# A change to a kernel

A Trainium2 kernel in Tile. Each change is traced through the code before it is run; then its result is given, and at the end why.

## The inputs

The reference program's inputs, by name, type and shape:

~~~text
x: float32 [2, 2048, 512]
cond_512: float32 [2, 256]
itok_BxS_0_999: int32 [2, 2048]
itok_BxS_0_4: int32 [2, 2048]
cond_64: float32 [2, 64]
fside_Bx32_0: float32 [2, 32]
mask_BxS_ik0: int32 [2, 2048]
L0_cond_weight: float32 [512, 512]
L0_cond_bias: float32 [512]
L0_cond_affine_w: float32 [512, 256]
L0_cond_affine_b: float32 [512]
L0_attn_alpha: float32 [1, 1, 512]
L0_attn_fc_w: float32 [512, 512]
L0_attn_fc_b: float32 [512]
L0_attn_fc_r_w: float32 [512, 512]
L0_attn_fc_r_b: float32 [512]
L0_attn_fc_i_w: float32 [512, 512]
L0_attn_fc_i_b: float32 [512]
L0_attn_fc_gate_w: float32 [512, 512]
L0_attn_fc_gate_b: float32 [512]
L0_attn_norm_w: float32 [512]
L0_attn_norm2_w: float32 [512]
L0_attn_mlp_gate_w: float32 [1536, 512]
L0_attn_mlp_gate_b: float32 [1536]
L0_attn_mlp_fc_w: float32 [1536, 512]
L0_attn_mlp_fc_b: float32 [1536]
L0_attn_out_w: float32 [512, 1536]
L0_attn_out_b: float32 [512]
L0_cond2_pw_g: float32 [500, 512]
L0_cond2_pw_b: float32 [500, 512]
L0_cond2_cp_g: float32 [5, 512]
L0_cond2_cp_b: float32 [5, 512]
L0_cond2_tm_g: float32 [5, 512]
L0_cond2_tm_b: float32 [5, 512]
L0_cond2_ms_g: float32 [3, 512]
L0_cond2_ms_b: float32 [3, 512]
L0_cond2_mem_W1: float32 [256, 512]
L0_cond2_mem_b1: float32 [512]
L0_cond2_mem_W2: float32 [512, 512]
L0_cond2_mem_b2: float32 [512]
L0_cond2_mem_g: float32 [512]
L0_cond2_mem_be: float32 [512]
L0_cond2_noi_W1: float32 [64, 512]
L0_cond2_noi_b1: float32 [512]
L0_cond2_noi_W2: float32 [512, 512]
L0_cond2_noi_b2: float32 [512]
L0_cond2_noi_g: float32 [512]
L0_cond2_noi_be: float32 [512]
L0_cond2_res_W1: float32 [32, 512]
L0_cond2_res_b1: float32 [512]
L0_cond2_res_W2: float32 [512, 512]
L0_cond2_res_b2: float32 [512]
L0_cond2_res_g: float32 [512]
L0_cond2_res_be: float32 [512]
L0_cond2_int_W1: float32 [3072, 512]
L0_cond2_int_b1: float32 [512]
L0_cond2_int_W2: float32 [512, 512]
L0_cond2_int_b2: float32 [512]
L0_cond2_int_g: float32 [512]
L0_cond2_int_be: float32 [512]
L0_cond2_aw: float32 [6]
L0_ffn_rhs: float32 [512, 512]
~~~

## The kernel

This version passes the check below. Parts that the changes do not touch are left out, as marked.

~~~python
from contextlib import ExitStack
import concourse.bass as bass
import concourse.tile as tile
from concourse import mybir
from concourse.bass import ts
from concourse.masks import make_identity
from concourse._compat import with_exitstack
FP = mybir.dt.float32
BF = mybir.dt.bfloat16
AF = mybir.ActivationFunctionType
ALU = mybir.AluOpType
AX = mybir.AxisListType
PSUM = bass.MemoryType.PSUM
DRAM = bass.MemoryType.DRAM
P = 128
B, L, D, F = 2, 2048, 512, 1536
C = D // P
FC = F // P
T = 512
J = T // P
NB = B * L // T
PER_B = L // T
NT = B * L // P
S = 2 * T
NS = B * L // S
PER_S = L // S
MAGIC = 12582912.0
_VECS = [
# ... lines 29 to 34 left out
_COL = {}
# ... lines 36 to 40 left out
NCOL = _n + 14
@with_exitstack
def adaln_attn_ffn(ctx: ExitStack, tc: tile.TileContext, a: dict, out: bass.AP):
    nc = tc.nc
    const = ctx.enter_context(tc.tile_pool(name="const", bufs=1))
    dram = ctx.enter_context(tc.tile_pool(name="dram", bufs=1, space=DRAM))
    small = ctx.enter_context(tc.tile_pool(name="small", bufs=2))
    def load_w(t, src):
        nc.sync.dma_start(t, src.rearrange("(c p) o -> p c o", p=P))
    cols = const.tile([P, NCOL], FP, name="cols")
    nc.sync.dma_start(cols, a["cols"])
    def col(name, k=0, n=1):
        at = _COL[name] + k
        return cols[:, at : at + n]
    scratch = [dram.tile([P, C, T], FP, tag=f"x2_{i}", name=f"x2_{i}") for i in range(NB)]
    y_d = [dram.tile([P, C, S], FP, tag=f"y_d{s}", name=f"y_d{s}") for s in range(NS)]
    h_d = [dram.tile([P, C, S], FP, tag=f"h_d{s}", name=f"h_d{s}") for s in range(NS)]
    hs_d = [dram.tile([P, C, S], FP, tag=f"hs_d{s}", name=f"hs_d{s}") for s in range(NS)]
    r2_d = [dram.tile([1, S], FP, tag=f"r2_d{s}", name=f"r2_d{s}") for s in range(NS)]
    pp_d = [dram.tile([P, 4, FC // 2, T], FP, tag=f"pp_d{s}", name=f"pp_d{s}") for s in range(NS)]
    cb = const.tile([P, C, B], FP, name="cb")
    vs = [const.tile([P, C, B], FP, name=f"v_{m}") for m in range(3)]
    hv = [const.tile([P, C, B], FP, name=f"hv_{m}") for m in range(3)]
    styles = const.tile([P, C, B], FP, name="styles")
    dcoef = const.tile([P, C, B], FP, name="dcoef")
    kal = const.tile([P, C], FP, name="kal")
    wsm = const.tile([P, 6], FP, name="wsm")
    def refine(r, v, t):
        nc.vector.scalar_tensor_tensor(t, r, -0.5, v, ALU.mult, ALU.mult)
        nc.vector.tensor_mul(t, t, r)
        nc.vector.scalar_tensor_tensor(r, t, 1.5, r, ALU.add, ALU.mult)
    ph1 = ctx.enter_context(ExitStack())
    wR = ph1.enter_context(tc.tile_pool(name="wR", bufs=7, side="right", reuse_waits="tile"))
    mm_ps = ph1.enter_context(tc.tile_pool(name="mm_ps", bufs=8, space=PSUM))
    def mm(name):
        return mm_ps.tile([P, T], FP, tag="mm", name=name)
    def weight(name):
        return wR.tile([P, 7, 2, 2 * P], FP, tag="w", name=name)
    def part(w, *shape):
        n, m = shape
        return w.rearrange("p a b c -> p (a b c)")[:, : n * m].rearrange("p (n m) -> p n m", m=m)
    def combine(w):
        nc.gpsimd.tensor_add(w[:, 4], w[:, 2], w[:, 3])
        nc.gpsimd.tensor_sub(w[:, 5], w[:, 4], w[:, 0])
        nc.gpsimd.tensor_sub(w[:, 2], w[:, 0], w[:, 2])
        nc.gpsimd.tensor_sub(w[:, 6], w[:, 1], w[:, 5])
    def by_chunks(w):
        return w.rearrange("(c p) o -> p c o", p=P)
    def product(ps, ws, slot, xs, u, first, last):
        n = 2 * len(ws)
        for k in range(n):
            nc.tensor.matmul(
                ps, ws[k // 2][:, slot, k % 2, ts(u, P)], xs[k],
                start=(first and k == 0), stop=(last and k == n - 1), skip_group_check=True,
            )
    def paired(ws, xs, name, tap, out11, out12, out21, out22, then=None):
        U = (0, 1)
        pa = [mm(f"{name}_a{u}") for u in U]
        k1, k2, k3 = {}, {}, {}
        X = xs(0)
# ... lines 101 to 103 left out
        pb = [mm(f"{name}_b{u}") for u in U]
        X = xs(1)
# ... lines 106 to 108 left out
        X = xs(2)
# ... lines 110 to 115 left out
        X = xs(3)
        for u in U:
            product(pd[u], ws, 4, X, u, True, False)
        X = xs(4)
# ... lines 120 to 123 left out
        X = xs(5)
# ... lines 125 to 127 left out
        X = xs(6)
# ... lines 129 to 132 left out
    actp = act.enter_context(tc.tile_pool(name="actp", bufs=2))
    tp = act.enter_context(tc.tile_pool(name="tp", bufs=6))
    def halves(name):
        return actp.tile([P, C, S], FP, tag="B", name=name)
    def operands(Bt, name):
        t1, t2, t4 = (
            actp.tile([P, 2, T], FP, tag=f"T{k}", name=f"{name}_{k}", bufs=1) for k in (1, 2, 4)
        )
        b11, b12 = Bt[:, 0:2, 0:T], Bt[:, 0:2, T:S]
        b21, b22 = Bt[:, 2:4, 0:T], Bt[:, 2:4, T:S]
        nc.vector.tensor_sub(t1, b12, b11)
        nc.vector.tensor_sub(t2, b22, t1)
        nc.vector.tensor_sub(b12, b22, b12)
        nc.vector.tensor_sub(t4, b21, t2)
        of = (b11, b21, t2, t1, b12, t4, b22)
        return lambda i: [of[i][:, k, :] for k in range(2)]
    def keep(u, ps, n):
        t = tp.tile([P, T], FP, tag="k", name=f"k{n}")
        nc.scalar.copy(t, ps)
        return t
    def row(name):
        return tp.tile([P, S], FP, tag="row", name=name, bufs=12)
    a_, b_ = slice(0, T), slice(T, S)
    def load_x(s):
        b, t0 = divmod(s, PER_S)
        t = halves(f"x_{s}")
        nc.sync.dma_start(t, by_chunks(a["xT"][b])[:, :, ts(t0, S)])
        return t
# ... lines 161 to 166 left out
    ident = const.tile([P, P], FP, name="ident")
    make_identity(nc, ident)
    identb = const.tile([P, P], BF, name="identb")
    nc.vector.tensor_copy(identb, ident)
    ones = const.tile([P, P], FP, name="ones")
    nc.vector.memset(ones, 1.0)
    one = ones[:, 0:1]
    epsc = const.tile([P, 1], FP, name="epsc")
    nc.vector.memset(epsc, 1e-6)
    ps = mm("ps_styles")
# ... lines 177 to 187 left out
    st2 = small.tile([P, C, B], FP, name="st2")
    nc.vector.tensor_mul(st2, styles, styles)
    wsq = []
    for c in range(C):
        t = tp.tile([P, T], FP, tag="k", name=f"wsq_{c}")
        nc.scalar.activation(t, condT[:, c, :], AF.Square)
        wsq.append(t)
    ps = mm("ps_dcoef")
# ... lines 196 to 202 left out
    dv = small.tile([P, 2, C * B], FP, name="dv")
# ... lines 204 to 221 left out
    sa = small.tile([P, 5, C], FP, name="sa")
# ... lines 223 to 237 left out
    smx = small.tile([P, 2], FP, name="smx")
# ... lines 239 to 244 left out
    def squares(tot, y):
        t = row("sq")
        nc.scalar.activation(t, y, AF.Square)
        if tot is not None:
            nc.vector.tensor_add(t, tot, t)
        return t
# ... lines 251 to 253 left out
        for k, half in enumerate((a_, b_)):
# ... lines 255 to 260 left out
        for ps, half in zip(pss, (a_, b_)):
# ... lines 262 to 268 left out
    def then():
        while rest:
            rest.pop(0)()
    def cond(s):
        b = s // PER_S
        xs = operands(x_first if s == 0 else load_x(s), f"xT_{s}")
        y = {}
        def at(o):
            if o not in y:
                y[o] = row(f"y_{s}_{o}")
            return y[o]
        def tap(u, ps, n):
            o = u if n < 3 else u + 2
            t = tp.tile([P, T], FP, tag="k", name=f"k{n}")
            nc.scalar.activation(
                t, ps, AF.Identity, scale=dcoef[:, o, b : b + 1], bias=col("L0_cond_bias", o)
            )
            return t
        def clip(o):
            nc.vector.tensor_scalar(y[o], y[o], 256.0, -256.0, ALU.min, ALU.max)
            nc.sync.dma_start(y_d[s][:, o, :], y[o])
        def put(o, half):
            def f(u, ps, kept):
                nc.vector.scalar_tensor_tensor(
                    at(u + o)[:, half], ps, dcoef[:, u + o, b : b + 1], kept, ALU.mult, ALU.add
                )
                if o == 0 and half is b_:
                    clip(u)
            return f
        def out21(u, ps):
            nc.scalar.activation(
                y[u + 2][:, a_], ps, AF.Identity, scale=dcoef[:, u + 2, b : b + 1],
                bias=col("L0_cond_bias", u + 2),
            )
            clip(u + 2)
# ... lines 304 to 307 left out
        def norm():
            r = inv_rms(tot, f"rms1_{s}")
            for c in range(C):
                nc.vector.scalar_tensor_tensor(
                    y[c], y[c], col("L0_attn_norm_w", c), r, ALU.mult, ALU.mult
                )
                nc.sync.dma_start(h_d[s][:, c, :], y[c])
        rest.append(norm)
        return xs
    w_rec = []
    def load_rec(o, behind):
        w = weight(f"w_rec_{o}")
        nc.vector.tensor_copy(w[0:1, 0:4, 0, 0:2 * P:P], behind)
        for u, (n1, n2) in enumerate((("w_r", "w_i"), ("w_fc", "w_g"))):
            for k, n in ((0, n1), (2, n2)):
                nc.sync.dma_start(
                    w[:, k : k + 2, :, ts(u, P)],
                    a[n].rearrange("(h c p) o -> p h c o", h=2, p=P)[:, :, :, ts(o, P)],
                )
        combine(w)
        w_rec.append(w)
    def recur(s, last):
        Bt = halves(f"h_{s}")
        nc.sync.dma_start(Bt, h_d[s])
        xs = operands(Bt, f"hT_{s}")
        new = small.tile([P, C], FP, tag="carry", name=f"carry_{s}")
        tot = None
        for o in range(C):
            y = row(f"yr_{s}_{o}")
            nc.sync.dma_start(y, y_d[s][:, o, :])
            r, i, f, g = (row(f"{n}_{s}_{o}") for n in "rifg")
            first, second = (r, f), (i, g)
            bias1 = (None, "L0_attn_fc_b")
            def out1(half):
                def put(u, ps, kept):
                    if u == 0:
                        nc.vector.tensor_add(r[:, half], ps, kept)
                    else:
                        nc.vector.scalar_tensor_tensor(
                            f[:, half], ps, col("L0_attn_fc_b", o), kept, ALU.add, ALU.add
                        )
                return put
            def out21(u, ps):
                if u == 0:
                    nc.scalar.activation(
                        i[:, a_], ps, AF.Sigmoid, bias=col("L0_attn_fc_i_b", o)
                    )
                else:
                    nc.scalar.activation(
                        g[:, a_], ps, AF.Gelu, bias=col("L0_attn_fc_gate_b", o)
                    )
            def out22(u, ps, kept):
                nc.vector.tensor_add((i, g)[u][:, b_], ps, kept)
            paired(
                [w_rec[o]], xs, f"rec_{s}_{o}", keep, out1(a_), out1(b_), out21, out22,
                then if o == 1 or s == 0 else None,
            )
            nc.scalar.activation(i[:, b_], i[:, b_], AF.Sigmoid, bias=col("L0_attn_fc_i_b", o))
            nc.scalar.activation(r, r, AF.Sigmoid, bias=col("L0_attn_fc_r_b", o))
            nc.scalar.activation(r, r, AF.Exp, scale=kal[:, o : o + 1])
            nc.vector.tensor_scalar(r, r, 1.0, None, ALU.min)
            nc.vector.tensor_mul(i, f, i)
            nc.scalar.activation(f, r, AF.Square)
            nc.scalar.activation(f, f, AF.Sqrt, scale=-1.0, bias=one)
            nc.vector.tensor_mul(i, f, i)
            nc.vector.tensor_tensor_scan(
                f, r, i, 0.0 if s % PER_S == 0 else last[:, o : o + 1], ALU.mult, ALU.add
            )
            nc.vector.tensor_copy(new[:, o : o + 1], f[:, S - 1 : S])
            nc.scalar.activation(g[:, b_], g[:, b_], AF.Gelu, bias=col("L0_attn_fc_gate_b", o))
            nc.vector.tensor_mul(g, f, g)
            nc.vector.tensor_add(y, y, g)
            nc.sync.dma_start(hs_d[s][:, o, :], y)
            tot = squares(tot, y)
        def norm():
            r = inv_rms(tot, f"rms2_{s}")
            nc.sync.dma_start(r2_d[s], r[0:1, :])
        rest.append(norm)
        return new
    w_up = [None] * (FC // 2)
    def load_up(p):
        w = weight(f"w_up_{p}")
        for u in range(2):
            for k, n in ((0, "w_mg"), (2, "w_mf")):
                nc.sync.dma_start(
                    w[:, k : k + 2, :, ts(u, P)],
                    a[n].rearrange("(h c p) f -> p h c f", h=2, p=P)[
                        :, :, :, ts(p + u * (FC // 2), P)
                    ],
                )
        combine(w)
        w_up[p] = w
    def up(s):
        Bt = halves(f"h2_{s}")
        nc.sync.dma_start(Bt, hs_d[s])
        r = row(f"r2_{s}")
        nc.sync.dma_start(r, r2_d[s].partition_broadcast(P))
        for c in range(C):
            nc.vector.scalar_tensor_tensor(
                Bt[:, c, :], Bt[:, c, :], col("L0_attn_norm2_w", c), r, ALU.mult, ALU.mult
            )
        xs = operands(Bt, f"h2T_{s}")
        for p in range(FC // 2):
            fs = (p, p + FC // 2)
            gate = [row(f"gate_{s}_{f}") for f in fs]
            prod = [row(f"prod_{s}_{f}") for f in fs]
            def out1(half):
                def put(u, ps, kept):
                    nc.vector.tensor_add(gate[u][:, half], ps, kept)
                    nc.scalar.activation(
                        gate[u][:, half], gate[u][:, half], AF.Gelu,
                        bias=col("L0_attn_mlp_gate_b", fs[u]),
                    )
                    if half is b_:
                        t = prod[u][:, b_]
                        nc.vector.tensor_mul(t, t, gate[u][:, b_])
                        nc.sync.dma_start(
                            pp_d[s][:, 2 * u : 2 * u + 2, p, :],
                            prod[u].rearrange("p (h t) -> p h t", h=2),
                        )
                return put
            def out21(u, ps):
                nc.vector.scalar_tensor_tensor(
                    prod[u][:, a_], ps, col("L0_attn_mlp_fc_b", fs[u]), gate[u][:, a_],
                    ALU.add, ALU.mult,
                )
            def out22(u, ps, kept):
                nc.vector.scalar_tensor_tensor(
                    prod[u][:, b_], ps, col("L0_attn_mlp_fc_b", fs[u]), kept, ALU.add, ALU.add
                )
            paired(
                [w_up[p]], xs, f"up_{s}_{p}", keep, out1(a_), out1(b_), out21, out22,
                then if p == 1 else None,
            )
    w_dn = []
    def load_dn(g):
        w = weight(f"w_dn_{g}")
        src = a["w_mo"].rearrange("(h c p) o -> p h c o", h=2, p=P)[:, :, 2 * g : 2 * g + 2, :]
        for k, o in ((0, 0), (2, D // 2)):
            for h in range(2):
                nc.sync.dma_start(w[:, k + h], src[:, h, :, o : o + D // 2])
        combine(w)
        w_dn.append(w)
    for s in range(NS):
        xs = cond(s)
        if s == 0:
            style(1)
            for o in range(C):
                load_rec(o, xs(5)[0][0:1, 0:8].rearrange("p (a b) -> p a b", b=2))
    for p in range(3):
        load_up(p)
    carry = None
    for s in range(NS):
        carry = recur(s, carry)
    for p in range(3, FC // 2):
        load_up(p)
    for s in range(NS):
        up(s)
    for g in range(3):
        load_dn(g)
    op = [part(weight(f"op_{n}"), FC // 2, T) for n in ("11", "21", "12", "22")]
    act.close()
    w3 = ctx.enter_context(tc.tile_pool(name="w3", bufs=6, reuse_waits="tile"))
    rq = w3.tile([P, C, D], BF, name="rq", bufs=1)
    rsbc = w3.tile([P, D], FP, name="rsbc", bufs=1)
    dn = ph1.enter_context(ExitStack())
    dp = dn.enter_context(tc.tile_pool(name="dp", bufs=1, reuse_waits="tile"))
    def w8(name):
        return w3.tile([P, C, D], FP, tag="w8", name=name)
    def tmp(name):
        return dp.tile([P, T], FP, tag="k", name=name, bufs=8)
    def down(s):
        b, t0 = divmod(s, PER_S)
        b11, b21, b12, b22 = op
        for k, t in ((0, b11), (2, b21), (1, b12), (3, b22)):
            nc.sync.dma_start(t, pp_d[s][:, k])
        res = []
        for o in range(C):
            t = dp.tile([P, S], FP, tag="res", name=f"res_{s}_{o}", bufs=4)
            x = dp.tile([P, S], FP, tag="xr", name=f"xr_{s}_{o}", bufs=1)
            nc.sync.dma_start(t, hs_d[s][:, o, :])
            nc.sync.dma_start(x, by_chunks(a["xT"][b])[:, o, ts(t0, S)])
            nc.vector.scalar_tensor_tensor(
                t, t, col("L0_attn_out_b", o), x, ALU.add, ALU.add
            )
            res.append(t)
        t2 = dp.tile([P, FC // 2, T], FP, tag="t2", name=f"t2_{s}")
        of = (b11, b21, t2, b11, b12, b21, b22)
        def xs(i):
            if i == 1:
                for h in (slice(0, 3), slice(3, 6)):
# ... lines 499 to 501 left out
            if i == 2:
                nc.vector.tensor_sub(b21, b21, t2)
            return [of[i][:, k, :] for k in range(FC // 2)]
        def tap(u, ps, n):
            t = tmp(f"dk{n}")
            o, half = {1: (u, a_), 2: (u, b_), 3: (u + 2, b_)}[n]
            nc.vector.tensor_add(t, ps, res[o][:, half])
            return t
        def store(o, half, ps, other):
            nc.vector.tensor_add(other, ps, other)
            nc.sync.dma_start(scratch[2 * s + (half is b_)][:, o, :], other)
# ... lines 513 to 518 left out
        )
    def state_hidden():
        w1 = w8("state_w1")
        nc.sync.dma_start(w1[:, 0:2, :], a["mem_W1"].rearrange("(c p) o -> p c o", p=P))
        nc.sync.dma_start(w1[:64, 2, :], a["noi_W1"])
        nc.sync.dma_start(w1[:32, 3, :], a["res_W1"])
        parts = {
            0: [(w1[:, j, :], col("cond_512", j * B, B)) for j in range(2)],
            1: [(w1[:64, 2, :], col("cond_64", 0, B)[:64])],
            2: [(w1[:32, 3, :], col("fside", 0, B)[:32])],
        }
        for m, name in enumerate(("mem", "noi", "res")):
            ps = mm(f"ps_sh_{m}")
            n = len(parts[m])
            for o in range(C):
                for j, (w, s) in enumerate(parts[m]):
                    nc.tensor.matmul(
                        ps[:, o * B : o * B + B], w[:, ts(o, P)], s,
                        start=(j == 0), stop=(j == n - 1),
                    )
            for o in range(C):
                nc.scalar.activation(
                    hv[m][:, o, :], ps[:, o * B : o * B + B], AF.Silu,
                    bias=col(f"L0_cond2_{name}_b1", o),
                )
    def over_channels(t, name):
        ps = mm(f"{name}_ps")
# ... lines 546 to 548 left out
        r = small.tile([P, B], FP, tag="vr", name=f"{name}_r")
# ... lines 550 to 552 left out
    def state_vector(m):
        name = ("mem", "noi", "res")[m]
        w2 = w8(f"state_w2_{m}")
        load_w(w2, a[f"{name}_W2"])
        v = vs[m]
        ps = mm(f"ps_sv_{m}")
        for o in range(C):
            for c in range(C):
                nc.tensor.matmul(
                    ps[:, o * B : o * B + B], w2[:, c, ts(o, P)], hv[m][:, c, :],
                    start=(c == 0), stop=(c == C - 1),
                )
        for o in range(C):
            nc.vector.tensor_scalar(
                v[:, o, :], ps[:, o * B : o * B + B], col(f"L0_cond2_{name}_b2", o), None, ALU.add
            )
        mean = over_channels(v, f"vm_{m}")
        for o in range(C):
            nc.vector.tensor_sub(v[:, o, :], v[:, o, :], mean)
        sq = small.tile([P, C, B], FP, tag="vsq", name=f"vsq_{m}")
        nc.vector.tensor_mul(sq, v, v)
        ve = over_channels(sq, f"vv_{m}")
        nc.vector.tensor_scalar(ve, ve, 1e-5, None, ALU.add)
        var = small.tile([P, 2, B], FP, tag="vn", name=f"vn_{m}")
        var, vt = var[:, 0, :], var[:, 1, :]
        nc.scalar.activation(var, ve, AF.Sqrt)
        nc.vector.reciprocal(var, var)
        refine(var, ve, vt)
        for o in range(C):
            nc.vector.tensor_mul(v[:, o, :], v[:, o, :], var)
            nc.vector.tensor_scalar(
                v[:, o, :], v[:, o, :], col(f"L0_cond2_{name}_g", o),
                col(f"L0_cond2_{name}_be", o), ALU.mult, ALU.add,
            )
    def quant_scale(scale, inv, amax):
        nc.vector.tensor_scalar(scale, amax, 1e-12, 1.0 / 127.0, ALU.max, ALU.mult)
        nc.vector.reciprocal(inv, scale)
    def quantize_rhs():
        rT = w8("rhsT")
        load_w(rT, a["rhsT"])
        s = small.tile([P, 3, C], FP, name="rhs_s")
        for n in range(C):
            nc.vector.tensor_reduce(
                s[:, 0, n : n + 1], rT[:, n, :], AX.X, ALU.max, apply_absolute_value=True
            )
        quant_scale(s[:, 1, :], s[:, 2, :], s[:, 0, :])
        pb = mm("ps_rsbc")
        sb = tmp("rhs_sb")
        for n in range(C):
            t = sb[:, ts(n, P)]
            nc.vector.tensor_scalar(t, ones, s[:, 1, n : n + 1], None, ALU.mult)
            nc.tensor.transpose(pb[:, ts(n, P)], t, ident)
        nc.vector.tensor_copy(rsbc, pb)
        for n in range(C):
            nc.vector.tensor_scalar(
                rT[:, n, :], rT[:, n, :], s[:, 2, n : n + 1], MAGIC, ALU.mult, ALU.add
            )
            nc.vector.tensor_scalar(rT[:, n, :], rT[:, n, :], -MAGIC, 127.0, ALU.add, ALU.min)
            pt = mm(f"ps_rq_{n}")
            for c in range(C):
                nc.tensor.transpose(pt[:, ts(c, P)], rT[:, n, ts(c, P)], ident)
            nc.vector.tensor_scalar(
                rq[:, :, ts(n, P)], pt.rearrange("p (c q) -> p c q", q=P), -127.0, None, ALU.max
            )
    early = {
        0: state_hidden,
        1: lambda: (state_vector(0), state_vector(1)),
        2: lambda: (state_vector(2), quantize_rhs()),
    }
    w1 = {}
    for s in range(NS - 1):
        down(s)
        early[s]()
    for k in (3, 4, 2, 0, 1, 5):
        w1[k] = w8(f"int_w1_{k}")
        load_w(w1[k], a["int_W1"][k * D : (k + 1) * D, :])
    for k in (2, 3, 4, 0, 1, 5):
        for c in range(C):
            nc.vector.tensor_scalar(
                w1[k][:, c, :], w1[k][:, c, :], wsm[:, k : k + 1], None, ALU.mult
            )
    ps = mm("ps_cb")
    for o in range(C):
        n = 0
        for m in range(3):
            for c in range(C):
                nc.tensor.matmul(
                    ps[:, o * B : o * B + B], w1[2 + m][:, c, ts(o, P)], vs[m][:, c, :],
                    start=(n == 0), stop=(n == 3 * C - 1),
                )
                n += 1
    for o in range(C):
        nc.vector.tensor_scalar(
            cb[:, o, :], ps[:, o * B : o * B + B], col("L0_cond2_int_b1", o), None, ALU.add
        )
    for m in (3, 4):
        for c in range(C):
            nc.gpsimd.tensor_add(w1[2][:, c, :], w1[2][:, c, :], w1[m][:, c, :])
    down(NS - 1)
    w2 = w8("int_w2")
    load_w(w2, a["int_W2"])
    dn.close()
    ph1.close()
    io = ctx.enter_context(tc.tile_pool(name="io", bufs=2, reuse_waits="tile"))
    ga = ctx.enter_context(tc.tile_pool(name="ga", bufs=2, reuse_waits="tile"))
    wk = ctx.enter_context(tc.tile_pool(name="wk", bufs=2, reuse_waits="tile"))
    tr_ps = ctx.enter_context(tc.tile_pool(name="tr_ps", bufs=2, space=PSUM, reuse_waits="tile"))
    m2_ps = ctx.enter_context(tc.tile_pool(name="m2_ps", bufs=4, space=PSUM, reuse_waits="tile"))
    rows = io.tile([P, 3, D], FP, tag="rows", name="rows", bufs=1)
    for k in range(3):
        nc.sync.dma_start(rows[:, k, :], a["rows"][k : k + 1, :].partition_broadcast(P))
    b2_bc, g_bc, be_bc = (rows[:, k, :] for k in range(3))
    idx = {}
    for n in ("idx_pw", "idx_c", "idx_m"):
        idx[n] = io.tile([P, NT], mybir.dt.int32, tag=n, name=n, bufs=1)
        nc.sync.dma_start(idx[n], a[n])
    def gather(n, t, table, rows_of):
        g = ga.tile([P, 2 * D], FP, tag=n, name=f"{n}_{t}")
        nc.gpsimd.indirect_dma_start(
            out=g, out_offset=None, in_=table,
            in_offset=bass.IndirectOffsetOnAxis(ap=rows_of[:, t : t + 1], axis=0),
        )
        return g[:, 0:D], g[:, D : 2 * D]
    def stats(mv, j, t, name):
        st = wk.tile([P, 6], FP, tag="st", name=f"{name}_st_{j}", bufs=4)
        nc.vector.bn_stats(st, t)
        nc.vector.bn_aggr(mv[:, j, :], st)
    def rstd_of(mv, name):
        r = wk.tile([P, J], FP, tag="rstd", name=f"{name}_rstd", bufs=4)
        v = wk.tile([P, 2, J], FP, tag="rv", name=f"{name}_rv", bufs=4)
        nc.vector.tensor_scalar(v[:, 0, :], mv[:, :, 1], 1e-5, None, ALU.add)
        nc.scalar.activation(r, v[:, 0, :], AF.Sqrt)
        nc.vector.reciprocal(r, r)
        refine(r, v[:, 0, :], v[:, 1, :])
        return r
    def normed(out_, in_, mv, r, j):
        nc.vector.tensor_scalar(
            out_, in_, mv[:, j, 0:1], r[:, j : j + 1], ALU.subtract, ALU.mult
        )
    def to_channels(dst, j, src, name):
        pt = tr_ps.tile([P, D], FP, tag="tr", name=name)
        for c in range(C):
            nc.tensor.transpose(pt[:, ts(c, P)], src[:, ts(c, P)], ident)
        nc.scalar.copy(dst[:, :, ts(j, P)], pt.rearrange("p (c q) -> p c q", q=P))
    def prep(i):
        x2T = io.tile([P, C, T], FP, tag="x2T", name=f"x2T_{i}")
        nc.sync.dma_start(x2T, scratch[i])
        x2n = io.tile([P, J, D], FP, tag="x2n", name=f"x2n_{i}", bufs=2)
        mv = wk.tile([P, J, 2], FP, tag="mv", name=f"mv1_{i}", bufs=4)
        for j in range(J):
            pt = tr_ps.tile([P, D], FP, tag="tr", name=f"tr_x_{i}_{j}")
            for c in range(C):
                nc.tensor.transpose(pt[:, ts(c, P)], x2T[:, c, ts(j, P)], ident)
            nc.scalar.copy(x2n[:, j, :], pt)
            stats(mv, j, x2n[:, j, :], f"s1_{i}")
        r = rstd_of(mv, f"r1_{i}")
        hT = io.tile([P, C, T], FP, tag="hT", name=f"hT_{i}", bufs=1)
        tT = io.tile([P, C, T], FP, tag="tT", name=f"tT_{i}", bufs=1)
        sT = io.tile([P, C, T], FP, tag="sT", name=f"sT_{i}", bufs=1)
        h0 = wk.tile([P, J, D], FP, tag="h0", name=f"h0_{i}", bufs=1)
        mv2 = wk.tile([P, J, 2], FP, tag="mv", name=f"mv2_{i}", bufs=4)
        for j in range(J):
            k = i * J + j
            pg, pb = gather("pw", k, a["pw"], idx["idx_pw"])
            tg, tb = gather("tm", k, a["tm"], idx["idx_c"])
            sg, sb = gather("ms", k, a["ms"], idx["idx_m"])
            ln = wk.tile([P, D], FP, tag="ln", name=f"ln_{k}")
            normed(ln, x2n[:, j, :], mv, r, j)
            nc.vector.tensor_mul(h0[:, j, :], ln, pg)
            nc.vector.tensor_add(h0[:, j, :], h0[:, j, :], pb)
            stats(mv2, j, h0[:, j, :], f"s2_{i}")
            for dst, g, b, n in ((tT, tg, tb, "t"), (sT, sg, sb, "s")):
                t = wk.tile([P, D], FP, tag=n, name=f"{n}_{k}")
                nc.vector.tensor_mul(t, ln, g)
                nc.gpsimd.tensor_add(t, t, b)
                to_channels(dst, j, t, f"tr_{n}_{k}")
        r = rstd_of(mv2, f"r2_{i}")
        for j in range(J):
            k = i * J + j
            cg, cbb = gather("cp", k, a["cp"], idx["idx_c"])
            t = h0[:, j, :]
            normed(t, t, mv2, r, j)
            nc.vector.tensor_mul(t, t, cg)
            nc.gpsimd.tensor_add(t, t, cbb)
            to_channels(hT, j, t, f"tr_h_{k}")
        return x2T, x2n, hT, tT, sT
    h1s, o4s, mvs = {}, {}, {}
    def up(i, x2T, hT, tT, sT):
        b = i // PER_B
        h1 = io.tile([P, C, T], FP, tag="h1", name=f"h1_{i}", bufs=1)
        for o in range(C):
            ps = m2_ps.tile([P, T], FP, tag="mm", name=f"ps_h1_{i}_{o}")
            n = 0
            for act, w in ((x2T, w1[2]), (tT, w1[1]), (sT, w1[5]), (hT, w1[0])):
                for c in range(C):
                    nc.tensor.matmul(
                        ps, w[:, c, ts(o, P)], act[:, c, :], start=(n == 0), stop=(n == 15)
                    )
                    n += 1
            nc.scalar.activation(h1[:, o, :], ps, AF.Silu, bias=cb[:, o, b : b + 1])
        h1s[i] = h1
    def down2(i):
        h1 = h1s.pop(i)
        o4 = wk.tile([P, J, D], FP, tag="o4", name=f"o4_{i}", bufs=1)
        mv = wk.tile([P, J, 2], FP, tag="mv", name=f"mv3_{i}", bufs=4)
        for j in range(J):
            ps = m2_ps.tile([P, D], FP, tag="mm", name=f"ps_o_{i}_{j}")
            for c in range(C):
                nc.tensor.matmul(
                    ps, h1[:, c, ts(j, P)], w2[:, c, :], start=(c == 0), stop=(c == C - 1)
                )
            nc.vector.tensor_add(o4[:, j, :], ps, b2_bc)
            stats(mv, j, o4[:, j, :], f"s3_{i}")
        o4s[i], mvs[i] = o4, mv
    def int8_product(i, x2n):
        o4, mv = o4s.pop(i), mvs.pop(i)
        r = rstd_of(mv, f"r3_{i}")
        qs = wk.tile([P, 3, J], FP, tag="qs", name=f"qs_{i}")
        for j in range(J):
            t = o4[:, j, :]
            normed(t, t, mv, r, j)
            nc.vector.tensor_mul(t, t, g_bc)
            nc.gpsimd.tensor_add(t, t, be_bc)
            nc.vector.tensor_reduce(
                qs[:, 0, j : j + 1], t, AX.X, ALU.max, apply_absolute_value=True
            )
        quant_scale(qs[:, 1, :], qs[:, 2, :], qs[:, 0, :])
        for j in range(J):
            t = o4[:, j, :]
            nc.vector.tensor_scalar(t, t, qs[:, 2, j : j + 1], MAGIC, ALU.mult, ALU.add)
            q = wk.tile([P, D], BF, tag="q", name=f"q_{i}_{j}")
            nc.vector.tensor_scalar(q, t, -MAGIC, 127.0, ALU.add, ALU.min)
            pt = tr_ps.tile([P, D], BF, tag="trq", name=f"trq_{i}_{j}")
            for c in range(C):
                nc.tensor.transpose(pt[:, ts(c, P)], q[:, ts(c, P)], identb)
            qT = wk.tile([P, D], BF, tag="qT", name=f"qT_{i}_{j}")
            nc.vector.tensor_scalar(qT, pt, -127.0, None, ALU.max)
            ps = m2_ps.tile([P, D], FP, tag="mm", name=f"ps_f_{i}_{j}")
            for c in range(C):
                nc.tensor.matmul(
                    ps, qT[:, ts(c, P)], rq[:, c, :], start=(c == 0), stop=(c == C - 1)
                )
            res = wk.tile([P, D], FP, tag="res", name=f"res_{i}_{j}")
            nc.vector.scalar_tensor_tensor(
                res, ps, qs[:, 1, j : j + 1], rsbc, ALU.mult, ALU.mult
            )
            nc.gpsimd.tensor_add(res, res, x2n[:, j, :])
            nc.sync.dma_start(out[ts(i * J + j, P), :], res)
    x2ns = {}
    for i in range(NB + 1):
        if i < NB:
            x2T, x2ns[i], hT, tT, sT = ready if i else prep(0)
            up(i, x2T, hT, tT, sT)
        if i > 0:
            int8_product(i - 1, x2ns.pop(i - 1))
        if i + 1 < NB:
            ready = prep(i + 1)
        if i < NB:
            down2(i)
def _arrays(i):
    import numpy as np
    def cat(*names):
        return np.concatenate([i[n] for n in names], axis=1)
    cols = np.zeros((P, NCOL), np.float32)
    for name, k in _VECS:
        cols[:, _COL[name] : _COL[name] + k] = i[name].reshape(k, P).T
    c512 = i["cond_512"].reshape(B, 2, P).transpose(2, 1, 0).reshape(P, 2 * B)
    cols[:, _COL["cond_512"] : _COL["cond_512"] + 2 * B] = c512
    cols[:64, _COL["cond_64"] : _COL["cond_64"] + B] = i["cond_64"].T
    cols[:32, _COL["fside"] : _COL["fside"] + B] = i["fside_Bx32_0"].T
    cols[:, _COL["aw"] : _COL["aw"] + 6] = np.broadcast_to(i["L0_cond2_aw"], (P, 6))
    def idx(n):
        return i[n].reshape(NT, P).T
    c2 = "L0_cond2_"
    got = {
        "cols": cols,
        "rows": np.stack([i[c2 + n] for n in ("int_b2", "int_g", "int_be")]),
        "xT": i["x"].transpose(0, 2, 1),
        "condT": i["L0_cond_weight"].T,
        "affT": i["L0_cond_affine_w"].T,
        "w_r": i["L0_attn_fc_r_w"].T,
        "w_i": i["L0_attn_fc_i_w"].T,
        "w_fc": i["L0_attn_fc_w"].T,
        "w_g": i["L0_attn_fc_gate_w"].T,
        "w_mg": i["L0_attn_mlp_gate_w"].T,
        "w_mf": i["L0_attn_mlp_fc_w"].T,
        "w_mo": i["L0_attn_out_w"].T,
        "pw": cat(c2 + "pw_g", c2 + "pw_b"),
        "cp": cat(c2 + "cp_g", c2 + "cp_b"),
        "tm": cat(c2 + "tm_g", c2 + "tm_b"),
        "ms": cat(c2 + "ms_g", c2 + "ms_b"),
        "idx_pw": idx("itok_BxS_0_999"),
        "idx_c": idx("itok_BxS_0_4"),
        "idx_m": idx("mask_BxS_ik0"),
        "int_W1": i[c2 + "int_W1"],
        "int_W2": i[c2 + "int_W2"],
        "rhsT": i["L0_ffn_rhs"].T,
    }
    for m in ("mem", "noi", "res"):
        for w in ("W1", "W2"):
            got[f"{m}_{w}"] = i[f"{c2}{m}_{w}"]
    return {k: np.ascontiguousarray(v) for k, v in got.items()}
def kernel(**inputs):
# ... lines 856 to 860 left out
    aps = {
        k: nc.dram_tensor(f"in_{k}", v.shape, mybir.dt.from_np(v.dtype), kind="ExternalInput").ap()
        for k, v in arrays.items()
    }
    out = nc.dram_tensor("out_y", (B * L, D), FP, kind="ExternalOutput").ap()
# ... lines 866 to 870 left out
~~~

## The check

Each version is built for the chip and then run in the instruction-level simulator with its race detector on. The run must end, and the outputs must be finite and agree with the reference within bounds. A version can fail by a data race, a semaphore race, a deadlock, NaN or inf, wrong values, a read of memory that it has not written, or a refusal by the build. The simulator fills memory that was never written with NaN and refuses most reads of bytes that still belong to an earlier tile. Tile gives a tile its slot at its first write; tiles of one tag take their slots in the order in which the code first writes them, while other ready work may be reordered; a deadlock over slots is found when the kernel is built. The race detector takes semaphore waits and drains, with what follows from them, as order. Queue order serves between TensorE's matmuls and transposes, except in the row-tile case below; on another engine it does not order a compute instruction's write after an earlier compute instruction's read, whatever the distance. It also counts as data races, when nothing orders them, two engines on one PSUM bank and 32-partition quadrant, reads included; two matmuls from different row tiles of one tiling mode into one bank and quadrant; and two Pool instructions in which different Q7 cores both read or both write the same 16 partitions, the cores being counted from each operand's start partition. A wait on an engine's compute instruction covers its earlier compute instructions. Most reads of SBUF or PSUM bytes last written under another tensor's name are refused, padding included.

## Change 1, to the kernel above

~~~diff
--- before.py
+++ after.py
@@ -58,7 +58,6 @@
     hs_d = [dram.tile([P, C, S], FP, tag=f"hs_d{s}", name=f"hs_d{s}") for s in range(NS)]
     r2_d = [dram.tile([1, S], FP, tag=f"r2_d{s}", name=f"r2_d{s}") for s in range(NS)]
     pp_d = [dram.tile([P, 4, FC // 2, T], FP, tag=f"pp_d{s}", name=f"pp_d{s}") for s in range(NS)]
-    cb = const.tile([P, C, B], FP, name="cb")
     vs = [const.tile([P, C, B], FP, name=f"v_{m}") for m in range(3)]
     hv = [const.tile([P, C, B], FP, name=f"hv_{m}") for m in range(3)]
     styles = const.tile([P, C, B], FP, name="styles")
@@ -326,6 +325,7 @@
                 )
         combine(w)
         w_rec.append(w)
+    ahead = []
     def recur(s, last):
         Bt = halves(f"h_{s}")
         nc.sync.dma_start(Bt, h_d[s])
@@ -336,6 +336,8 @@
             y = row(f"yr_{s}_{o}")
             nc.sync.dma_start(y, y_d[s][:, o, :])
             r, i, f, g = (row(f"{n}_{s}_{o}") for n in "rifg")
+            if s == NS - 1 and o == C - 1:
+                ahead.append(up_norm(0))
             first, second = (r, f), (i, g)
             bias1 = (None, "L0_attn_fc_b")
             def out1(half):
@@ -362,6 +364,8 @@
                 [w_rec[o]], xs, f"rec_{s}_{o}", keep, out1(a_), out1(b_), out21, out22,
                 then if o == 1 or s == 0 else None,
             )
+            if s == NS - 1 and o == C - 1:
+                ahead.append(operands(ahead.pop(), "h2T_0"))
             nc.scalar.activation(i[:, b_], i[:, b_], AF.Sigmoid, bias=col("L0_attn_fc_i_b", o))
             nc.scalar.activation(r, r, AF.Sigmoid, bias=col("L0_attn_fc_r_b", o))
             nc.scalar.activation(r, r, AF.Exp, scale=kal[:, o : o + 1])
@@ -397,7 +401,7 @@
                 )
         combine(w)
         w_up[p] = w
-    def up(s):
+    def up_norm(s):
         Bt = halves(f"h2_{s}")
         nc.sync.dma_start(Bt, hs_d[s])
         r = row(f"r2_{s}")
@@ -406,7 +410,8 @@
             nc.vector.scalar_tensor_tensor(
                 Bt[:, c, :], Bt[:, c, :], col("L0_attn_norm2_w", c), r, ALU.mult, ALU.mult
             )
-        xs = operands(Bt, f"h2T_{s}")
+        return Bt
+    def up(s, xs):
         for p in range(FC // 2):
             fs = (p, p + FC // 2)
             gate = [row(f"gate_{s}_{f}") for f in fs]
@@ -462,14 +467,21 @@
     for p in range(3, FC // 2):
         load_up(p)
     for s in range(NS):
-        up(s)
+        up(s, ahead.pop() if s == 0 else operands(up_norm(s), f"h2T_{s}"))
     for g in range(3):
         load_dn(g)
-    op = [part(weight(f"op_{n}"), FC // 2, T) for n in ("11", "21", "12", "22")]
+    op = [weight(f"op_{n}") for n in ("11", "21", "12", "22")]
+    xr = [w.rearrange("p a b c -> p (a b c)")[:, FC // 2 * T :] for w in op]
+    op = [part(w, FC // 2, T) for w in op]
     act.close()
     w3 = ctx.enter_context(tc.tile_pool(name="w3", bufs=6, reuse_waits="tile"))
     rq = w3.tile([P, C, D], BF, name="rq", bufs=1)
     rsbc = w3.tile([P, D], FP, name="rsbc", bufs=1)
+    R = 10
+    onehot = w3.tile([P, NT, 3, R], BF, name="onehot", bufs=1)
+    tables = w3.tile([3 * R, 4, D], BF, name="tables", bufs=1)
+    idx_pw = w3.tile([P, NT], mybir.dt.int32, name="idx_pw", bufs=1)
+    betas = w3.tile([P, 3, C, R], FP, name="betas", bufs=1)
     dn = ph1.enter_context(ExitStack())
     dp = dn.enter_context(tc.tile_pool(name="dp", bufs=1, reuse_waits="tile"))
     def w8(name):
@@ -484,12 +496,13 @@
         res = []
         for o in range(C):
             t = dp.tile([P, S], FP, tag="res", name=f"res_{s}_{o}", bufs=4)
-            x = dp.tile([P, S], FP, tag="xr", name=f"xr_{s}_{o}", bufs=1)
             nc.sync.dma_start(t, hs_d[s][:, o, :])
-            nc.sync.dma_start(x, by_chunks(a["xT"][b])[:, o, ts(t0, S)])
-            nc.vector.scalar_tensor_tensor(
-                t, t, col("L0_attn_out_b", o), x, ALU.add, ALU.add
-            )
+            for k, half in enumerate((a_, b_)):
+                x = xr[2 * (o % 2) + k]
+                nc.sync.dma_start(x, by_chunks(a["xT"][b])[:, o, ts(PER_S * t0 + k, T)])
+                nc.vector.scalar_tensor_tensor(
+                    t[:, half], t[:, half], col("L0_attn_out_b", o), x, ALU.add, ALU.add
+                )
             res.append(t)
         t2 = dp.tile([P, FC // 2, T], FP, tag="t2", name=f"t2_{s}")
         of = (b11, b21, t2, b11, b12, b21, b22)
@@ -614,8 +627,52 @@
             nc.vector.tensor_scalar(
                 rq[:, :, ts(n, P)], pt.rearrange("p (c q) -> p c q", q=P), -127.0, None, ALU.max
             )
+    def one_hots():
+        nc.sync.dma_start(idx_pw, a["idx_pw"])
+        row_of = small.tile([P, R], FP, name="row_of")
+        for k in range(R):
+            nc.vector.memset(row_of[:, k : k + 1], float(k - (0 if k < 5 else 5 if k < 8 else 8)))
+        ids = small.tile([P, 3, NT], FP, name="ids")
+        for k, n in enumerate(("idx_c", "idx_m")):
+            raw = small.tile([P, NT], mybir.dt.int32, tag="raw", name=n)
+            nc.sync.dma_start(raw, a[n])
+            nc.vector.tensor_copy(ids[:, k, :], raw)
+        nc.vector.memset(ids[:, 2, : NT // 2], 0.0)
+        nc.vector.memset(ids[:, 2, NT // 2 :], 1.0)
+        for k, (lo, hi) in enumerate(((0, 5), (5, 8), (8, 10))):
+            shape = [P, NT, hi - lo]
+            for n in range(3):
+                nc.vector.tensor_tensor(
+                    onehot[:, :, n, lo:hi],
+                    ids[:, k, :].unsqueeze(2).to_broadcast(shape),
+                    row_of[:, lo:hi].unsqueeze(1).to_broadcast(shape), ALU.is_equal,
+                )
+    def split(k, t):
+        for n in range(3):
+            h = dp.tile([R, D], BF, tag="kb", name=f"tab_{k}_{n}")
+            nc.vector.tensor_copy(h, t)
+            if n < 2:
+                nc.vector.tensor_sub(t, t, h)
+            nc.sync.dma_start(tables[n * R : n * R + R, k, :], h)
+    def class_tables():
+        nc.vector.memset(betas, 0.0)
+        ps = mm("ps_betas")
+        for k, (n, lo, m) in enumerate((("tm", 0, 5), ("ms", 5, 3), ("cp", 0, 5))):
+            t = tmp(f"gain_{n}")[:R]
+            nc.vector.memset(t, 0.0)
+            nc.sync.dma_start(t[lo : lo + m], a[n][:, 0:D])
+            split(k, t)
+            t = tmp(f"bias_{n}")
+            nc.sync.dma_start(t[0:m], a[n][:, D : 2 * D])
+            for c in range(C):
+                p = ps[:, (k * C + c) * 8 : (k * C + c) * 8 + m]
+                nc.tensor.transpose(p, t[0:m, ts(c, P)], ident[0:m, 0:m])
+            nc.vector.tensor_copy(
+                betas[:, k, :, lo : lo + m],
+                ps.rearrange("p (k c m) -> p k c m", k=16, c=C)[:, k, :, 0:m],
+            )
     early = {
-        0: state_hidden,
+        0: lambda: (state_hidden(), one_hots(), class_tables()),
         1: lambda: (state_vector(0), state_vector(1)),
         2: lambda: (state_vector(2), quantize_rhs()),
     }
@@ -631,20 +688,21 @@
             nc.vector.tensor_scalar(
                 w1[k][:, c, :], w1[k][:, c, :], wsm[:, k : k + 1], None, ALU.mult
             )
-    ps = mm("ps_cb")
-    for o in range(C):
-        n = 0
-        for m in range(3):
-            for c in range(C):
-                nc.tensor.matmul(
-                    ps[:, o * B : o * B + B], w1[2 + m][:, c, ts(o, P)], vs[m][:, c, :],
-                    start=(n == 0), stop=(n == 3 * C - 1),
-                )
-                n += 1
-    for o in range(C):
-        nc.vector.tensor_scalar(
-            cb[:, o, :], ps[:, o * B : o * B + B], col("L0_cond2_int_b1", o), None, ALU.add
-        )
+    ps = mm("ps_bias")
+    n = 0
+    for k, m in ((0, 2), (1, 0), (5, 1), (2, 3), (3, 4), (4, 5)):
+        for c in range(C):
+            if m < 3:
+                lhsT = betas[:, m, c, :]
+            else:
+                lhsT = small.tile([P, R], FP, tag="vec", name=f"vec_{m}_{c}", bufs=4)
+                nc.vector.memset(lhsT[:, 0:8], 0.0)
+                nc.vector.tensor_copy(lhsT[:, 8:10], vs[m - 3][:, c, :])
+            nc.tensor.matmul(ps[:R], lhsT, w1[k][:, c, :], start=(n == 0), stop=(n == 6 * C - 1))
+            n += 1
+    t = tmp("bias_rows")[:R]
+    nc.vector.tensor_copy(t, ps[:R])
+    split(3, t)
     for m in (3, 4):
         for c in range(C):
             nc.gpsimd.tensor_add(w1[2][:, c, :], w1[2][:, c, :], w1[m][:, c, :])
@@ -654,25 +712,14 @@
     dn.close()
     ph1.close()
     io = ctx.enter_context(tc.tile_pool(name="io", bufs=2, reuse_waits="tile"))
-    ga = ctx.enter_context(tc.tile_pool(name="ga", bufs=2, reuse_waits="tile"))
     wk = ctx.enter_context(tc.tile_pool(name="wk", bufs=2, reuse_waits="tile"))
     tr_ps = ctx.enter_context(tc.tile_pool(name="tr_ps", bufs=2, space=PSUM, reuse_waits="tile"))
+    g_ps = ctx.enter_context(tc.tile_pool(name="g_ps", bufs=2, space=PSUM, reuse_waits="tile"))
     m2_ps = ctx.enter_context(tc.tile_pool(name="m2_ps", bufs=4, space=PSUM, reuse_waits="tile"))
     rows = io.tile([P, 3, D], FP, tag="rows", name="rows", bufs=1)
     for k in range(3):
         nc.sync.dma_start(rows[:, k, :], a["rows"][k : k + 1, :].partition_broadcast(P))
     b2_bc, g_bc, be_bc = (rows[:, k, :] for k in range(3))
-    idx = {}
-    for n in ("idx_pw", "idx_c", "idx_m"):
-        idx[n] = io.tile([P, NT], mybir.dt.int32, tag=n, name=n, bufs=1)
-        nc.sync.dma_start(idx[n], a[n])
-    def gather(n, t, table, rows_of):
-        g = ga.tile([P, 2 * D], FP, tag=n, name=f"{n}_{t}")
-        nc.gpsimd.indirect_dma_start(
-            out=g, out_offset=None, in_=table,
-            in_offset=bass.IndirectOffsetOnAxis(ap=rows_of[:, t : t + 1], axis=0),
-        )
-        return g[:, 0:D], g[:, D : 2 * D]
     def stats(mv, j, t, name):
         st = wk.tile([P, 6], FP, tag="st", name=f"{name}_st_{j}", bufs=4)
         nc.vector.bn_stats(st, t)
@@ -694,63 +741,81 @@
         for c in range(C):
             nc.tensor.transpose(pt[:, ts(c, P)], src[:, ts(c, P)], ident)
         nc.scalar.copy(dst[:, :, ts(j, P)], pt.rearrange("p (c q) -> p c q", q=P))
-    def prep(i):
-        x2T = io.tile([P, C, T], FP, tag="x2T", name=f"x2T_{i}")
+    def block(tag, i, bufs=2):
+        return io.tile([P, C, T], FP, tag=tag, name=f"{tag}_{i}", bufs=bufs)
+    def load(i):
+        x2T = block("x2T", i)
         nc.sync.dma_start(x2T, scratch[i])
-        x2n = io.tile([P, J, D], FP, tag="x2n", name=f"x2n_{i}", bufs=2)
+        pw = []
+        for j in range(J):
+            g = wk.tile([P, 2 * D], FP, tag="pw", name=f"pw_{i}_{j}", bufs=2)
+            nc.gpsimd.indirect_dma_start(
+                out=g, out_offset=None, in_=a["pw"],
+                in_offset=bass.IndirectOffsetOnAxis(
+                    ap=idx_pw[:, i * J + j : i * J + j + 1], axis=0
+                ),
+            )
+            pw.append((g[:, 0:D], g[:, D : 2 * D]))
+        return {"x2T": x2T, "pw": pw}
+    def by_tokens(i, k):
+        x2n = k["x2n"] = io.tile([P, J, D], FP, tag="x2n", name=f"x2n_{i}")
         mv = wk.tile([P, J, 2], FP, tag="mv", name=f"mv1_{i}", bufs=4)
         for j in range(J):
             pt = tr_ps.tile([P, D], FP, tag="tr", name=f"tr_x_{i}_{j}")
             for c in range(C):
-                nc.tensor.transpose(pt[:, ts(c, P)], x2T[:, c, ts(j, P)], ident)
+                nc.tensor.transpose(pt[:, ts(c, P)], k["x2T"][:, c, ts(j, P)], ident)
             nc.scalar.copy(x2n[:, j, :], pt)
             stats(mv, j, x2n[:, j, :], f"s1_{i}")
+        po = tr_ps.tile([3 * R, T], BF, tag="tr", name=f"tr_oh_{i}")
+        for j in range(J):
+            nc.tensor.transpose(
+                po[:, ts(j, P)], onehot[:, i * J + j].rearrange("p n r -> p (n r)"), identb
+            )
+        k["oh"] = wk.tile([3 * R, T], BF, tag="oh", name=f"oh_{i}")
+        nc.scalar.copy(k["oh"], po)
         r = rstd_of(mv, f"r1_{i}")
-        hT = io.tile([P, C, T], FP, tag="hT", name=f"hT_{i}", bufs=1)
-        tT = io.tile([P, C, T], FP, tag="tT", name=f"tT_{i}", bufs=1)
-        sT = io.tile([P, C, T], FP, tag="sT", name=f"sT_{i}", bufs=1)
-        h0 = wk.tile([P, J, D], FP, tag="h0", name=f"h0_{i}", bufs=1)
+        h0 = k["h0"] = wk.tile([P, J, D], FP, tag="h0", name=f"h0_{i}", bufs=1)
         mv2 = wk.tile([P, J, 2], FP, tag="mv", name=f"mv2_{i}", bufs=4)
-        for j in range(J):
-            k = i * J + j
-            pg, pb = gather("pw", k, a["pw"], idx["idx_pw"])
-            tg, tb = gather("tm", k, a["tm"], idx["idx_c"])
-            sg, sb = gather("ms", k, a["ms"], idx["idx_m"])
-            ln = wk.tile([P, D], FP, tag="ln", name=f"ln_{k}")
+        k["ln"] = []
+        for j in range(J):
+            pg, pb = k["pw"][j]
+            ln = wk.tile([P, D], FP, tag="ln", name=f"ln_{i}_{j}", bufs=4)
             normed(ln, x2n[:, j, :], mv, r, j)
+            k["ln"].append(ln)
             nc.vector.tensor_mul(h0[:, j, :], ln, pg)
             nc.vector.tensor_add(h0[:, j, :], h0[:, j, :], pb)
             stats(mv2, j, h0[:, j, :], f"s2_{i}")
-            for dst, g, b, n in ((tT, tg, tb, "t"), (sT, sg, sb, "s")):
-                t = wk.tile([P, D], FP, tag=n, name=f"{n}_{k}")
-                nc.vector.tensor_mul(t, ln, g)
-                nc.gpsimd.tensor_add(t, t, b)
-                to_channels(dst, j, t, f"tr_{n}_{k}")
         r = rstd_of(mv2, f"r2_{i}")
         for j in range(J):
-            k = i * J + j
-            cg, cbb = gather("cp", k, a["cp"], idx["idx_c"])
-            t = h0[:, j, :]
-            normed(t, t, mv2, r, j)
-            nc.vector.tensor_mul(t, t, cg)
-            nc.gpsimd.tensor_add(t, t, cbb)
-            to_channels(hT, j, t, f"tr_h_{k}")
-        return x2T, x2n, hT, tT, sT
+            normed(h0[:, j, :], h0[:, j, :], mv2, r, j)
+    def by_channels(i, k):
+        lnT, hT = k["lnT"], k["hT"] = block("lnT", i), block("hT", i)
+        for j in range(J):
+            to_channels(lnT, j, k["ln"][j], f"tr_l_{i}_{j}")
+        for j in range(J):
+            to_channels(hT, j, k["h0"][:, j, :], f"tr_h_{i}_{j}")
+    def gains(i, k):
+        tT = k["tT"] = block("tT", i)
+        lnT, hT = k["lnT"], k["hT"]
+        for n, dst, src in ((0, tT, lnT), (1, lnT, lnT), (2, hT, hT)):
+            for c in range(C):
+                ps = g_ps.tile([P, T], FP, tag="g", name=f"gain_{i}_{n}_{c}")
+                nc.tensor.matmul(ps, tables[:, n, ts(c, P)], k["oh"], start=True, stop=True)
+                nc.vector.tensor_mul(dst[:, c, :], ps, src[:, c, :])
     h1s, o4s, mvs = {}, {}, {}
-    def up(i, x2T, hT, tT, sT):
-        b = i // PER_B
-        h1 = io.tile([P, C, T], FP, tag="h1", name=f"h1_{i}", bufs=1)
-        for o in range(C):
-            ps = m2_ps.tile([P, T], FP, tag="mm", name=f"ps_h1_{i}_{o}")
-            n = 0
-            for act, w in ((x2T, w1[2]), (tT, w1[1]), (sT, w1[5]), (hT, w1[0])):
-                for c in range(C):
-                    nc.tensor.matmul(
-                        ps, w[:, c, ts(o, P)], act[:, c, :], start=(n == 0), stop=(n == 15)
-                    )
-                    n += 1
-            nc.scalar.activation(h1[:, o, :], ps, AF.Silu, bias=cb[:, o, b : b + 1])
-        h1s[i] = h1
+    def up(i, k, o):
+        if o == 0:
+            h1s[i] = block("h1", i, 1)
+        ps = m2_ps.tile([P, T], FP, tag="mm", name=f"ps_h1_{i}_{o}")
+        nc.tensor.matmul(ps, tables[:, 3, ts(o, P)], k["oh"], start=True, stop=False)
+        n = 0
+        for act, w in ((k["x2T"], w1[2]), (k["tT"], w1[1]), (k["lnT"], w1[5]), (k["hT"], w1[0])):
+            for c in range(C):
+                n += 1
+                nc.tensor.matmul(
+                    ps, w[:, c, ts(o, P)], act[:, c, :], start=False, stop=(n == 16)
+                )
+        nc.scalar.activation(h1s[i][:, o, :], ps, AF.Silu, bias=col("L0_cond2_int_b1", o))
     def down2(i):
         h1 = h1s.pop(i)
         o4 = wk.tile([P, J, D], FP, tag="o4", name=f"o4_{i}", bufs=1)
@@ -764,27 +829,31 @@
             nc.vector.tensor_add(o4[:, j, :], ps, b2_bc)
             stats(mv, j, o4[:, j, :], f"s3_{i}")
         o4s[i], mvs[i] = o4, mv
-    def int8_product(i, x2n):
-        o4, mv = o4s.pop(i), mvs.pop(i)
+    def rounded(i):
+        o4, mv = o4s[i], mvs.pop(i)
         r = rstd_of(mv, f"r3_{i}")
         qs = wk.tile([P, 3, J], FP, tag="qs", name=f"qs_{i}")
         for j in range(J):
             t = o4[:, j, :]
             normed(t, t, mv, r, j)
             nc.vector.tensor_mul(t, t, g_bc)
-            nc.gpsimd.tensor_add(t, t, be_bc)
+            nc.vector.tensor_add(t, t, be_bc)
             nc.vector.tensor_reduce(
                 qs[:, 0, j : j + 1], t, AX.X, ALU.max, apply_absolute_value=True
             )
         quant_scale(qs[:, 1, :], qs[:, 2, :], qs[:, 0, :])
+        q = []
         for j in range(J):
             t = o4[:, j, :]
             nc.vector.tensor_scalar(t, t, qs[:, 2, j : j + 1], MAGIC, ALU.mult, ALU.add)
-            q = wk.tile([P, D], BF, tag="q", name=f"q_{i}_{j}")
-            nc.vector.tensor_scalar(q, t, -MAGIC, 127.0, ALU.add, ALU.min)
-            pt = tr_ps.tile([P, D], BF, tag="trq", name=f"trq_{i}_{j}")
+            q.append(wk.tile([P, D], BF, tag="q", name=f"q_{i}_{j}", bufs=4))
+            nc.vector.tensor_scalar(q[j], t, -MAGIC, 127.0, ALU.add, ALU.min)
+        return q, qs
+    def int8_product(i, q, qs, x2n):
+        for j in range(J):
+            pt = tr_ps.tile([P, D], BF, tag="tr", name=f"trq_{i}_{j}")
             for c in range(C):
-                nc.tensor.transpose(pt[:, ts(c, P)], q[:, ts(c, P)], identb)
+                nc.tensor.transpose(pt[:, ts(c, P)], q[j][:, ts(c, P)], identb)
             qT = wk.tile([P, D], BF, tag="qT", name=f"qT_{i}_{j}")
             nc.vector.tensor_scalar(qT, pt, -127.0, None, ALU.max)
             ps = m2_ps.tile([P, D], FP, tag="mm", name=f"ps_f_{i}_{j}")
@@ -792,23 +861,37 @@
                 nc.tensor.matmul(
                     ps, qT[:, ts(c, P)], rq[:, c, :], start=(c == 0), stop=(c == C - 1)
                 )
-            res = wk.tile([P, D], FP, tag="res", name=f"res_{i}_{j}")
+            res = o4s[i][:, j, :]
             nc.vector.scalar_tensor_tensor(
                 res, ps, qs[:, 1, j : j + 1], rsbc, ALU.mult, ALU.mult
             )
-            nc.gpsimd.tensor_add(res, res, x2n[:, j, :])
+            nc.vector.tensor_add(res, res, x2n[:, j, :])
             nc.sync.dma_start(out[ts(i * J + j, P), :], res)
-    x2ns = {}
-    for i in range(NB + 1):
-        if i < NB:
-            x2T, x2ns[i], hT, tT, sT = ready if i else prep(0)
-            up(i, x2T, hT, tT, sT)
-        if i > 0:
-            int8_product(i - 1, x2ns.pop(i - 1))
-        if i + 1 < NB:
-            ready = prep(i + 1)
-        if i < NB:
-            down2(i)
+        o4s.pop(i)
+    k = load(0)
+    by_tokens(0, k)
+    by_channels(0, k)
+    gains(0, k)
+    last = None
+    for i in range(NB):
+        nxt = load(i + 1) if i + 1 < NB else None
+        up(i, k, 0)
+        if last:
+            q = rounded(i - 1)
+        up(i, k, 1)
+        if nxt:
+            by_tokens(i + 1, nxt)
+        if last:
+            int8_product(i - 1, *q, last["x2n"])
+        up(i, k, 2)
+        if nxt:
+            by_channels(i + 1, nxt)
+        up(i, k, 3)
+        if nxt:
+            gains(i + 1, nxt)
+        down2(i)
+        last, k = k, nxt
+    int8_product(NB - 1, *rounded(NB - 1), last["x2n"])
 def _arrays(i):
     import numpy as np
     def cat(*names):
~~~

### Trace

1. The diff, hunk by hunk.
   - `cb` goes.
   - `ahead` is added. In the last `recur` (s=3, o=3), `up_norm(0)` runs before `paired` and `operands(..., "h2T_0")` after it (tags B, row, T1/T2/T4).
   - `up` is split into `up_norm(s)` and `up(s, xs)`.
   - `op` keeps whole weight tiles, and `xr` is their tail.
   - `onehot`, `tables`, `idx_pw` and `betas` are added in `w3`.
   - `down` loads x by halves into `xr`; dp tag xr goes.
   - `one_hots`, `split` and `class_tables` are added (`small`, dp tags k and kb, one mm bank).
   - `ps_cb` becomes `ps_bias`, ten rows, split into `tables[:, 3]`.
   - Pool `ga` goes, `g_ps` is added, and trq moves to tag tr.
   - `prep` becomes `load`, `by_tokens`, `by_channels` and `gains`; `up` goes by o; `int8_product` is split by `rounded`; the last loop is reordered.

2. Does the early `up_norm(0)` read written data and find slots? `hs_d[0]` comes from `recur(0)`. `r2_d[0]` comes from its `norm`, run by `then` inside `recur(1)`. Tag B has 2 slots: h_3 holds one, and h2_0 takes h_2's, whose matmuls were written earlier. Row r2_0 needs only earlier rows to be released. T1/T2/T4 have one slot each. Their new tiles come after the `paired` call of o=3, the last reader of h_3's operands, so the wait points backwards. `ahead` holds Bt, then the operand function, and `up(0)` pops it. This part is sound.

3. `xr` extents: a weight tile has 7·2·256 = 3584 floats per partition, `part` takes 6·512 = 3072, and 512 remain. `ts(PER_S * t0 + k, T)` gives 0, 512, 1024, 1536 for t0 = 0, 1 and k = 0, 1, which covers the row. Each x DMA precedes its read under the same tile name, and the b11..b22 DMAs stand first on the same queue. `op` tiles are still first written in list order. Closed by those lines.

4. One-hots: `row_of` holds 0–4, 0–2, 0–1. The three `lo:hi` ranges cover all ten columns for each n, so `onehot` is full. NT is 32, so tiles 0–15 are batch 0. Gain rows outside a class range are zero by `memset(t, 0.0)`. Three bf16 parts replace each fp32 table, and each matmul sums them in fp32. The table heights (5, 3, 5) match the printed input shapes.

5. Bias rows: betas 2, 0, 1 pair with w1[0], w1[1], w1[5], as hT, tT, sT did; vs[0..2] pair with w1[2..4] before the Pool additions. n runs 0 to 23, and `6 * C - 1` is 23. `int_b1` now enters as activation bias. `class_tables` uses columns up to 96 of one bank and copies only 0:m. Values agree.

6. PE operands: the 30-row bf16 matmul opens the bank with `start=True`, and sixteen fp32 matmuls follow with `start=False`. `tensor_mul(dst, ps, src)` has a single PSUM input, as the Trainium skill's "PSUM — Partial Sum Buffer" page requires. tr 2 + g 2 + mm 4 = 8 banks, so PSUM fits.

7. Space with `dp` open: wR 100352, w3 61920, dp 46080, in all 208352 bytes. Printed const tiles without `cols` add about 1632 and printed small tiles about 2240, each padded to 32 bytes: 212224. The Trainium skill's "SBUF — State Buffer" page gives about 208 KiB usable, or 212992. That leaves about 600 bytes for `cols` and anything in left-out lines. Some 130 columns would take 544 bytes. NCOL is not printed, so the total cannot be completed; a refusal is possible but not shown.

8. The last loop: i=0: `load(1)`, `up(0,0)`, `up(0,1)`, `by_tokens(1)` writes x2n_1, then `down2(0)`. x2n_0 stays live because `int8_product(0, ..)` reads it. Tag x2n uses the pool's `bufs=2`, so both slots are held.

9. i=1: `last` is block 0, `k` block 1, `nxt` block 2. The order written is `by_tokens(i + 1, nxt)` and then `int8_product(i - 1, *q, last["x2n"])`. So x2n_2 is first written, by `nc.scalar.copy(x2n[:, j, :], pt)`, while x2n_0 still has its reader `nc.vector.tensor_add(res, res, x2n[:, j, :])` ahead and x2n_1 awaits trip 2. Three tiles want two slots. The old loop ran `int8_product(i - 1, ..)` before `prep(i + 1)`.

10. Can reordering let `int8_product(0)` go first? It needs a tile trq_0_0 of tag tr, which has 2 slots. The code writes tr_x_2_0 to tr_x_2_3 and tr_oh_2 of that tag before trq_0_0, and tiles of one tag are first written in that order. tr_x_2_0 and tr_x_2_1 can fill both slots, but their only reader is the copy into x2n_2, which has no slot. tr_x_2_2 therefore cannot be written, nor trq_0_0 after it. Without trq_0_0 there is no qT, no `ps_f_0_0` and no addition that reads x2n_0, so x2n_0 is never released. The cycle is x2n_0 → trq → tr_x_2 → copy → x2n_2 → x2n_0, and no other work breaks it.

11. Some of the remaining tags of the loop.
    - pw: 2 slots for 4 gathers per block; only the Pool queue waits, and `by_tokens` reads them in order.
    - ln (4), h0 (1), lnT, hT, tT, x2T (2): earlier readers are written before each reuse.
    - o4 (1): `int8_product(i - 1)` stands before `down2(i)`.
    - q (4): each block's four are read before the next `rounded`.

    None of these adds a cycle.

12. Weighing: the slot cycle at i=1 is certain on every schedule, since both orders in it are fixed by the code. The build, which finds slot deadlocks, should stop there. The narrow space total is only a possible rival. The forecast is a deadlock over tag x2n together with tag tr.

Verdict before the run: it deadlocks (chance of passing: 4 in 100).

### Result

The version deadlocked.

~~~text
DeadlockException: Deadlock detected!
Tile pw_2_2_5382 (needed by I-5385, InstDMACopy from kernel.py::752) is waiting for a slot of tag 'pw' of pool 'wk' (bufs=2); all of that tag's slots are held by pw_2_0_5374, pw_2_1_5378.
Tile x2T_3_5786 (needed by I-5787, InstDMACopy from kernel.py::748) is waiting for a slot of tag 'x2T' of pool 'io' (bufs=2); all of that tag's slots are held by x2T_1_5057, x2T_2_5372.
Tile x2n_2_5468 (needed by I-5475, InstTensorCopy from kernel.py::767) is waiting for a slot of tag 'x2n' of pool 'io' (bufs=2); all of that tag's slots are held by x2n_0_4875, x2n_1_5114.
Tile tr_x_2_2_5488 (needed by I-5489, InstMatmult from kernel.py::766) is waiting for a slot of tag 'tr' of pool 'tr_ps' (bufs=2); all of that tag's slots are held by tr_x_2_0_5470, tr_x_2_1_5479.
If the tiles on a line above must be live at the same time, raise bufs= for their tag or give some of them another tag.
  line 949, in kernel: with tile.TileContext(nc) as tc:
~~~

## Trying a fix

Steps 9 and 10 found it: x2n_2_5468 waits on x2n_0_4875 and x2n_1_5114, while tr_x_2_2_5488 finds tag tr held by tr_x_2_0_5470 and tr_x_2_1_5479. The pw and x2T lines only follow. Running int8_product before by_tokens frees x2n_0 without another slot.

~~~diff
--- before.py
+++ after.py
@@ -880,8 +880,8 @@
             q = rounded(i - 1)
         up(i, k, 1)
+        if last:
+            int8_product(i - 1, *q, last["x2n"])
         if nxt:
             by_tokens(i + 1, nxt)
-        if last:
-            int8_product(i - 1, *q, last["x2n"])
         up(i, k, 2)
         if nxt:
~~~

With the swap, the last reader of x2n_0 and all four trq_0 tiles precede x2n_2 and tr_x_2, so both tags wait backwards and two slots suffice. Once by_tokens(2) runs, it frees the pw slots, and up(1) frees x2T_1. No tile is added, so space is unchanged. The remaining risk is what the deadlock hid, such as a race in the new one-hot code. Chance of passing: 85 in 100.

The patched version passed the check.

The pass confirms that two slots of x2n and tr suffice once the product comes first, and that the deadlock hid no later fault that the check finds; the patched version was not run on a chip. The patch cures the fault for the check. It gives up writing the next block's `by_tokens` ahead of the last block's product, and keeps the rest of the change. `bufs=3` on x2n is another place, at 8192 bytes per partition.

## Why change 1 failed

The deciding rule is the check's: tiles of one tag are first written in code order, so other ready work may move, but trq_0_0 may not pass the tr_x_2 tiles. The pending reader of x2n_0 was behind it. The earlier kernel also had two x2n slots, but ran `int8_product(i - 1, ...)` before `prep(i + 1)`, and its trq tiles had a tag of their own.

On a chip. The build stops while the instructions are being ordered, so no program exists and nothing reaches a chip.

The trace in hindsight. The forecast of a deadlock was right. Steps 9 and 10 decided it, and both hold; the message names both tags with the holders that the trace gave.

Recounted: step 7's 100352 + 61920 + 46080 = 208352 bytes, 212224 with the 1632 and 2240, and about 600 left below about 212,800. That sum rested on unprinted NCOL and left-out lines; the patched version keeps those pools and passes, which settles the space doubt for the check. Step 2 rested partly on the left-out body of `paired`; the pass answers that for the simulator. The patched version still issues four gathers per block into two pw slots, so its pass bears out step 11 on that tag.

To carry over. When a loop is reordered so that the next block's tiles are first written before the last block's final reader, count the live tiles of each tag against its `bufs`. A count above `bufs` deadlocks only if the pending reader cannot go first, so check whether it needs a tile of another tag whose earlier tiles in code order cannot be released until the waiting tile is written.
